# A change to a kernel

A Trainium2 kernel in raw Bass. Each change is traced through the code before it is run; then its result is given, and at the end why.

## The inputs

The reference program's inputs, by name, type and shape:

~~~text
L0_attn_a_x: float32 [4, 2048, 256]
L0_attn_a_Wq: float32 [256, 256]
L0_attn_a_bq: float32 [256]
L0_attn_a_Wk: float32 [256, 256]
L0_attn_a_bk: float32 [256]
L0_attn_a_Wv: float32 [256, 256]
L0_attn_a_bv: float32 [256]
L0_attn_a_Wo: float32 [256, 256]
L0_attn_a_bo: float32 [256]
L0_attn_b_W_KQV: float32 [768, 256]
L0_attn_b_W_O: float32 [256, 256]
L0_ffn_scores: float32 [1024, 8]
L0_ffn_expert_weights: float32 [1024, 2]
L0_ffn_expert_indices: int32 [1024, 2]
L0_ffn_w1: float32 [8, 256, 1024]
L0_ffn_w2: float32 [8, 1024, 256]
L0_ffn_bias: float32 [256]
~~~

## The kernel

This version passes the check below. Parts that the changes do not touch are left out, as marked.

~~~python
from contextlib import ExitStack
import numpy as np
import concourse.bass as bass
from concourse import mybir
F32 = mybir.dt.float32
BF16 = mybir.dt.bfloat16
I32 = mybir.dt.int32
ALU = mybir.AluOpType
ACT = mybir.ActivationFunctionType
AX_X = mybir.AxisListType.X
P = 128
B, L, D = 4, 2048, 256
H, DH = 16, 16
KD = D // P
TT = L // P
QW = 512
NQ = L // QW
E, FF, TOPK = 8, 1024, 2
# ... lines 19 to 24 stand in the diff
LOWEST = -3.0e38
SLOTS = 4
GROUP = 4
NPART = 6
Q_PARTS = (0, 0, 0, 1, 1, 2)
K_PARTS = (0, 1, 2, 0, 1, 0)
POS = 12
# ... lines 32 to 38 stand in the diff
HI_UNITS = sum(1 for qb, _, _ in UNIT if qb >= TT // 2)
LO, HI = -1, -2
LO_STEP, HI_STEP = 5, 32
FIRST_LO = next(n for n, x in enumerate(BLOCK) if x[0] == 1)
# ... lines 43 to 45 left out
FIRST_HI = 36
FIRST_STREAM = list(range(FIRST_HI)) + [HI] + list(range(FIRST_HI, UNITS))
ITEMS = UNITS + 2
MBANKS = 3
# ... lines 50 to 59 left out
def projections():
    seq = [("q", u) for u in range(2 * NQ)] + [("v", t) for t in range(TT // 2)]
    rest = [x for i in range(TT // 2) for x in (("v", TT // 2 + i), ("q", 2 * NQ + i))]
    done = 0
    for i, x in enumerate(rest):
        seq.append(x)
        while done < len(FIRST_STREAM) * (i + 1) // len(rest):
            seq.append(("m", done))
            done += 1
# ... lines 69 to 78 stand in the diff
        def sem(name):
            return ctx.enter_context(nc.semaphore(name))
        xb = sb("xb", [P, TT, D])
        xn = sb("xn", [P, TT, D])
        xT_f = sb("xT", [P, KD * L])
        parts_f = sb("parts", [P, 12 * L // 2])
        stack_f = sb("stacks", [P, 2 * SLOTS * L // 2])
        v_all = sb("v_all", [P, TT, D])
        v_head = sb("v_head", [P, 2, TT, 2 * DH])
        probs = sb("probs", [P, 8, QW])
# ... lines 89 to 92 left out
        cosb = sb("cosb", [P, L])
        sinb = sb("sinb", [P, L])
        fb_bc = sb("fb_bc", [P, D])
        bqk = sb("bqk", [P, 2, KD])
        identf = sb("identf", [P, P])
# ... lines 98 to 107 left out
        r1 = sb("r1", [P, TT])
        rstd = sb("rstd", [P, TT])
        part_max = sb("part_max", [P, TT, NQ])
        negmax = sb("negmax", [P, TT])
        cres = sb("cres", [P, 2, TT // 2])
        cpart = sb("cpart", [P, 2, 3, TT // 2], BF16)
        crow = sb("crow", [3 * TT // 2, 2, P], BF16)
# ... lines 115 to 135 stand in the diff
            return stacks[:, 2 * s, :]
        def k_stack(s):
            return stacks[:, 2 * s + 1, :]
        ps_s = ctx.enter_context(nc.psum_tensor("ps_s", [P, 3, QW], F32))
        ps_m = ctx.enter_context(nc.psum_tensor("ps_m", [P, MBANKS, QW], F32))
        ps_acc = ctx.enter_context(nc.psum_tensor("ps_acc", [P, QW], F32))
        ps_o = ctx.enter_context(nc.psum_tensor("ps_o", [P, QW], F32))
# ... lines 143 to 150 stand in the diff
        consts_in = sem("consts_in")
        weights_in = sem("weights_in")
        xb_in = sem("xb_in")
        xn_in = sem("xn_in")
        x_stored = sem("x_stored")
# ... lines 156 to 159 left out
        dve_step = sem("dve_step")
        pool_step = sem("pool_step")
# ... lines 162 to 164 left out
        xn_ready = sem("xn_ready")
        xn_turned = sem("xn_turned")
        xT_ready = sem("xT_ready")
        v_mm = sem("v_mm")
        v_ready = sem("v_ready")
        qk_mm = sem("qk_mm")
        rotated = sem("rotated")
        roped = sem("roped")
        part1_out = sem("part1_out")
        res_out = sem("res_out")
        part2_out = sem("part2_out")
        qk_split = sem("qk_split")
# ... lines 177 to 184 left out
        acc_out = sem("acc_out")
        sum_mm = sem("sum_mm")
# ... lines 187 to 189 left out
        o_norm = sem("o_norm")
        stack_free = sem("stack_free")
        ot_mm = sem("ot_mm")
        ot_out = sem("ot_out")
        y_mm = sem("y_mm")
        y_added = sem("y_added")
# ... lines 196 to 207 stand in the diff
        def upto(per, ly, b16, n, more=0):
            return b16 * per + (per * (ly * B * H + n) + more)
        def item_count(ly, hb, h, at):
            if h is None:
# ... lines 212 to 218 stand in the diff
            return ((res_out, rotated)[ly] if kind == "q" else v_ready,
                    b16 + (i + 1 if ly and kind == "q" else ly * B * TT + i + 1))
        block = ctx.enter_context(nc.Block())
        @block.sync
# ... lines 223 to 229 stand in the diff
            def weights(ly):
                w, w_o = ((w_a, wo_a), (w_b, wo_b))[ly]
                n = w.shape[1]
                sp.dma_start(wqkv[:, :, 0:n], w.rearrange("(k p) n -> p k n", p=P)).then_inc(weights_in, 16)
                sp.dma_start(wo[:, :, :], w_o.rearrange("(k p) n -> p k n", p=P)).then_inc(weights_in, 16)
                for s in range(SLOTS):
                    sp.dma_start(k_stack(s)[c_row[ly]:c_row[ly] + 3, :], ones_rows).then_inc(ones_in, 16)
            def load_stack(ly, b16, h):
                s = h % SLOTS
                half, r = h // 8, 16 * (h % 8)
                sp.wait_ge(stack_free, upto(1, ly, b16, h, 1))
                sp.sem_inc(passed, 1)
                if h % 8 == 0:
                    sp.wait_ge(qk_split, upto(1, ly, b16, 8 * half + 8))
                for stack, source, proj in ((q_stack(s), Q_PARTS, 0), (k_stack(s), K_PARTS, 1)):
                    for g, i in enumerate(source):
                        to = prod_row[ly] + 16 * g
                        sp.dma_start(stack[to:to + 16, :], part(proj, half, i)[r:r + 16, :]).then_inc(stack_in[s], 16)
                if ly == 0:
                    sp.dma_start(q_stack(s)[0:POS, :], q_pos[h]).then_inc(stack_in[s], 16)
                    sp.dma_start(k_stack(s)[0:POS, :], k_pos[h]).then_inc(stack_in[s], 16)
            def load_rows(ly, b16, h, g):
                s = h % SLOTS
                first = (TT // 2 * P, 0)[g]
                if g:
                    before = item_count(ly, b16, h, LO_STEP + 1 if h + 1 < H else 0)
                elif h == 0:
                    before = item_count(ly, b16, None, FIRST_HI)
                else:
                    before = item_count(ly, b16, h - 1, HI_STEP + 2)
                sp.wait_ge(item_used, before + 1)
                for i in range(3):
                    row = q_stack(s)[c_row[ly] + i:c_row[ly] + i + 1, first:first + TT // 2 * P]
                    sp.dma_start(row, crow[TT // 2 * i:TT // 2 * (i + 1), g, :]).then_inc(rows_in[g][s], 16)
# ... lines 264 to 274 stand in the diff
                x_from = (x_in, x_a)[ly]
                for h in range(3):
                    load_stack(ly, b16, h)
                load_rows(ly, b16, 0, 0)
                load_rows(ly, b16, 0, 1)
                sp.wait_ge(x_stored, b * 32 + (ly * stored + 1))
                sp.sem_inc(passed, 1)
                sp.dma_start(xb[:, :, :], rows_of(x_from, b)).then_inc(xb_in, 16)
                sp.wait_ge(xn_turned, turned(ly, b16, TT))
                sp.sem_inc(passed, 1)
                if last:
                    sp.dma_start(xn[:, 0:NFT, :], rows_of(x_raw, ROUTED, NFT)).then_inc(xn_in, 16)
                else:
                    sp.dma_start(xn[:, :, :], rows_of(x_from, b + 1)).then_inc(xn_in, 16)
                for h in range(H):
                    if h + 3 < H:
                        load_stack(ly, b16, h + 3)
                    if h + 1 < H:
                        load_rows(ly, b16, h + 1, 0)
# ... lines 294 to 299 stand in the diff
                sp.sem_inc(passed, 1)
                sp.dma_start(rows_of(x_raw, b, NFT), xb[:, 0:NFT, :]).then_inc(x_stored, 16)
                sp.wait_ge(x_staged, upto(1, ly, b16, TT))
                sp.sem_inc(passed, 1)
                sp.dma_start(rows_of((x_a, out)[ly], b), staged).then_inc(x_stored, 16)
            for ly in range(2):
                weights(ly)
                if ly == 0:
                    sp.dma_start(xn[:, :, :], rows_of(x_in, 0)).then_inc(xn_in, 16)
# ... lines 309 to 324 stand in the diff
                sp.wait_ge(x_stored, (ly + 1) * stored + 1)
        @block.gpsimd
# ... lines 327 to 334 stand in the diff
                pool.tensor_copy(v_head[:, slot, :, 0:DH], v_all[:, :, bass.ds(DH * h, DH)])\
                    .then_inc(v_head_ready, 1)
            def split_max(ly, hb, h, g):
                cols = (slice(TT // 2, TT), slice(0, TT // 2))[g]
                pool.wait_ge(m_ready, upto(2, ly, hb, h, g + 1))
                pool.sem_inc(passed, 1)
                pool.tensor_copy(cpart[:, g, 0, :], negmax[:, cols]).then_inc(pool_step, 1)
                pool.wait_ge(pool_step, upto(2 * per_group, ly, hb, h, steps + g * per_group + 1))
                pool.tensor_tensor(cres[:, g, :], negmax[:, cols], cpart[:, g, 0, :], ALU.subtract)\
                    .then_inc(pool_step, 1)
                pool.wait_ge(pool_step, upto(2 * per_group, ly, hb, h, steps + g * per_group + 2))
                pool.sem_inc(passed, 1)
                pool.tensor_copy(cpart[:, g, 1, :], cres[:, g, :]).then_inc(pool_step, 1)
                pool.wait_ge(pool_step, upto(2 * per_group, ly, hb, h, steps + g * per_group + 3))
                pool.tensor_tensor(cpart[:, g, 2, :], cres[:, g, :], cpart[:, g, 1, :], ALU.subtract)\
                    .then_inc(c_ready, 1)
            def head(ly, hb, h, slot, col_head):
# ... lines 352 to 394 stand in the diff
                for t in range(n):
                    act.wait_ge(xn_turned, turned(ly, b16, t + 1))
                    act.activation(xT[:, :, t * P:(t + 1) * P],
                                   ps_m[:, t % MBANKS, 0:D].rearrange("p (k n) -> p k n", k=KD), ACT.Copy)\
                        .then_inc(xT_ready, 1)
# ... lines 400 to 402 left out
            def acc_evac(ly, hb, h, qt):
                act.wait_ge(pv_mm, upto(GROUPS, ly, hb, h, {3: 4, 2: 7, 1: 9, 0: 10}[qt]))
                if qt == NQ - 1:
                    act.wait_ge(sum_mm, upto(1, ly, hb, h, 1))
                act.activation(acc_sb[:, qt, :], ps_acc[:, :], ACT.Copy).then_inc(acc_out, 1)
# ... lines 408 to 414 left out
            def head(ly, hb, h, j, more, after):
                for dh, n in steps_of(h):
                    if not dh or more:
                        exp_block(ly, hb, h + dh, (j + dh) % GROUP, n, False)
                    if not dh and n in ACC_STEP:
                        acc_evac(ly, hb, h, ACC_STEP[n])
                    if not more and not dh and n == 28:
                        std(after)
                    if dh and n == 3:
                        acc_evac(ly, hb, h, 0)
                    if dh and n == SUM_STEP + 1:
                        act.wait_ge(sum_mm, upto(1, ly, hb, h, 2))
                        act.activation(osum[:, :], ps_o[:, :], ACT.Copy).then_inc(sum_out, 1)
            def place(u, i):
                half, proj, n = u // 8, u // 4 % 2, u % 4
                return part(proj, half, i)[:, n * QW:(n + 1) * QW]
            def part1(ly, b16, u):
                half, proj = u // 8, u // 4 % 2
# ... lines 433 to 446 left out
            for ly in range(2):
# ... lines 448 to 455 left out
                with act.Fori(0, B) as b:
# ... lines 457 to 473 left out
                    act.wait_ge(qk_split, upto(1, ly, b16, TT))
                    for n in range(ROT):
                        exp_block(ly, b16, 0, 0, n, True)
                    with act.Fori(0, H // GROUP - 1) as i:
                        hb = b16 + GROUP * i
                        for j in range(GROUP):
                            head(ly, hb, j, j, True, None)
                    for j in range(GROUP):
                        h = H - GROUP + j
                        head(ly, b16, h, j, h + 1 < H, b + (ly * (B + 1) + 1))
                    for t in range(TT):
                        act.wait_ge(ot_mm, upto(1, ly, b16, t + 1))
# ... lines 486 to 508 stand in the diff
                    if t >= MBANKS:
                        pe.wait_ge(xT_ready, turned(ly, b16, t - MBANKS + 1))
                    for k in range(KD):
                        mm = pe.transpose(ps_m[:, t % MBANKS, k * P:(k + 1) * P], xn[:, t, k * P:(k + 1) * P],
                                          identf[:, :])
                    mm.then_inc(xn_turned, 1)
            def project(ly, b16, job):
                kind, i = JOBS[job]
# ... lines 517 to 519 left out
                if kind == "v":
                    to = ring(job * (1, 2)[ly])
                    for k in range(KD):
                        mm = pe.matmul(to[:, 0:D], xT[:, k, i * P:(i + 1) * P], wqkv[:, k, 2 * D:3 * D],
                                       start=(k == 0), stop=(k == KD - 1))
                    mm.then_inc(v_mm, 1)
                    return
                half, proj, n = i // 8, i // 4 % 2, i % 4
# ... lines 528 to 530 left out
                for bank, at in outs:
                    at += half * P
                    for k in range(KD):
                        mm = pe.matmul(ring(bank), wqkv[:, k, at:at + P], xT[:, k, n * QW:(n + 1) * QW],
                                       start=(k == 0), stop=(k == KD - 1))
                mm.then_inc(qk_mm, 1)
            def item(ly, hb, h, at, what, slot):
                before = item_count(ly, hb, h, at)
# ... lines 539 to 550 left out
                rows = c_row[ly]
# ... lines 552 to 620 left out
            def head(ly, hb, h, slot, more, more2):
                for dh, n in steps_of(h):
                    if not dh:
                        one_block(ly, hb, h, n, slot, more, False)
                        continue
                    if more:
                        one_block(ly, hb, h + 1, n, (slot + 1) % SLOTS, more2, False)
                    if 4 * (GROUPS - 1) + PV_LAG - BLOCKS == n:
                        times_v(ly, hb, h, GROUPS - 1, slot)
                    if n == SUM_STEP:
                        sum_up(ly, hb, h)
                    if n == TURN_STEP:
                        turn_sum(ly, hb, h)
            for ly in range(2):
# ... lines 635 to 637 left out
                with pe.Fori(0, B) as b:
# ... lines 639 to 658 left out
                    pe.wait_ge(o_norm, upto(1, ly, b16, H, 1))
                    for t in range(TT + 2):
                        if t < TT:
                            if t >= MBANKS:
                                pe.wait_ge(ot_out, upto(1, ly, b16, t - MBANKS + 1))
                            for k in range(KD):
                                mm = pe.transpose(ps_m[:, t % MBANKS, k * P:(k + 1) * P], oh[:, t, k * P:(k + 1) * P],
                                                  identf[:, :])
                            mm.then_inc(ot_mm, 1)
                        if t >= 2:
                            pe.wait_ge(ot_out, upto(1, ly, b16, t - 1))
                            if t - 2 >= 4:
                                pe.wait_ge(y_added, upto(1, ly, b16, t - 5))
                            for k in range(KD):
                                mm = pe.matmul(ring(t - 2)[:, 0:D], o_t[:, (t - 2) % 4, k * P:(k + 1) * P],
# ... lines 674 to 715 stand in the diff
                    return nth * ln_steps + (setup_steps + k)
                dve.wait_ge(xn_in, nth * 16 + 16)
                for t in range(TT):
                    mm = dve.bn_stats(stats[:, t, :], xn[:, t, :])
                mm.then_inc(dve_step, 1)
                dve.wait_ge(dve_step, base(1))
                dve.sem_inc(passed, 1)
                for t in range(TT):
                    mm = dve.bn_aggr(mv[:, t, :], stats[:, t, :])
                mm.then_inc(dve_step, 1)
                dve.wait_ge(dve_step, base(2))
                dve.tensor_scalar_add(vpe[:, :], mv[:, :, 1], EPS).then_inc(var_ready, 1)
                dve.wait_ge(sd_ready, nth + 1)
                dve.reciprocal(r0[:, :], sd[:, :]).then_inc(dve_step, 1)
                dve.wait_ge(dve_step, base(3))
                dve.tensor_tensor(r1[:, :], r0[:, :], r0[:, :], ALU.mult).then_inc(dve_step, 1)
                dve.wait_ge(dve_step, base(4))
                dve.tensor_tensor(r1[:, :], r1[:, :], vpe[:, :], ALU.mult).then_inc(dve_step, 1)
                dve.wait_ge(dve_step, base(5))
# ... lines 735 to 741 left out
            def use_item(ly, hb, h, at, what):
                before = item_count(ly, hb, h, at)
# ... lines 744 to 775 left out
            def head(ly, hb, h, more, more2, col, nth):
                if not more:
                    for n in range(ROT, BLOCKS):
                        beside(ly, hb, h, more, n)
                    norm(nth)
                for dh, n in steps_of(h):
                    if dh and more:
                        beside(ly, hb, h + 1, more2, n)
                    if not dh and more:
                        beside(ly, hb, h, more, n)
                normalise(ly, hb, h, col)
# ... lines 787 to 814 left out
            for ly in range(2):
                with dve.Fori(0, B) as b:
# ... lines 817 to 844 left out
                    dve.wait_ge(xb_in, 16 * (b + 1) + 16 * ly * (B + 1))
                    for t in range(TT + 1):
                        if t < TT:
                            dve.wait_ge(y_mm, upto(1, ly, b16, t + 1))
                            dve.tensor_tensor(xb[:, t, :], xb[:, t, :], ring(t)[:, 0:D], ALU.add)\
                                .then_inc(y_added, 1)
                        if ly == 0 and t >= 1:
# ... lines 852 to 872 stand in the diff
    from concourse.bass_utils import run_bass_kernel_spmd as run
    bf = ml_dtypes.bfloat16
    g = {k: np.asarray(v) for k, v in inputs.items()}
    x = np.roll(g["L0_attn_a_x"], ROUTED, axis=0).reshape(B * L, D)
    w_a = np.concatenate([g["L0_attn_a_Wq"].T, g["L0_attn_a_Wk"].T, g["L0_attn_a_Wv"].T], axis=1)
    kqv = g["L0_attn_b_W_KQV"]
    wk, wq, wv = kqv[0:D], kqv[D:2 * D], kqv[2 * D:]
    swap = np.arange(D) ^ 1
    w_b = np.concatenate([wq.T, wk.T, wv.T, wq[swap].T, wk[swap].T], axis=1)
    bqk = np.stack([g["L0_attn_a_bq"].reshape(KD, P).T, g["L0_attn_a_bk"].reshape(KD, P).T], axis=1)
# ... lines 883 to 886 left out
    cos_t = np.cos(freqs).astype(np.float32)[:, feat // 2].T
    sin_t = (np.sin(freqs).astype(np.float32)[:, feat // 2] * np.where(feat % 2, 1, -1)).T.astype(np.float32)
# ... lines 889 to 895 left out
    q_pos = np.zeros((H, POS, L), np.float32)
    k_pos = np.zeros((H, POS, L), np.float32)
# ... lines 898 to 903 left out
    eye = np.eye(P, dtype=np.float32)
# ... lines 905 to 912 left out
    def rows(v):
        return np.ascontiguousarray(np.broadcast_to(v[None, :], (P, D)))
    arrays = {
        "x_in": x, "w_a": w_a, "wo_a": g["L0_attn_a_Wo"].T, "bqk_a": bqk, "bv_a": rows(g["L0_attn_a_bv"]),
# ... lines 917 to 922 stand in the diff
    nc = bacc.Bacc("TRN2", target_bir_lowering=False, num_devices=1)
    aps, maps = {}, {}
    for name, a in arrays.items():
        a = np.ascontiguousarray(a)
        maps[name + "_dram"] = a
        aps[name] = nc.dram_tensor(name + "_dram", a.shape, mybir.dt.from_np(a.dtype), kind="ExternalInput").ap()
# ... lines 929 to 932 left out
    res = run(nc, [maps], core_ids=[0])
    return np.roll(res.results[0]["out_dram"].reshape(B, L, D), -ROUTED, axis=0)
~~~

## The check

Each version is built for the chip and then run in the instruction-level simulator with its race detector on. The run must end, and the outputs must be finite and agree with the reference within bounds. A version can fail by a data race, a semaphore race, a deadlock, NaN or inf, wrong values, a read of memory that it has not written, or a refusal by the build. The simulator fills memory that was never written with NaN and refuses most reads of bytes that still belong to an earlier tile.

## Change 1, to the kernel above

~~~diff
--- before.py
+++ after.py
@@ -19,6 +19,10 @@
 FT = 1024
 NFT = FT // P
 NF = FF // P
+ET = 2 * P
+ETILES = (FT * TOPK + E * (ET - 1)) // ET
+assert ETILES % 2
+J = NFT * TOPK
 ROUTED = 2
 EPS = 1e-5
 MASKED = -1e30
@@ -32,7 +36,7 @@
 UNITS = sum(4 * (qt + 1) for qt in range(NQ))
 BLOCKS = sum(4 * (qt + 1) for qt in range(NQ))
 LOADS = 2 * NPART
-CONSTS = 16 * 13
+CONSTS = 16 * 15
 BLOCK = [(qt, kb, max(0, P * (kb - 4 * qt))) for qt in reversed(range(NQ)) for kb in range(4 * qt + 4)]
 UNIT = [(qb, kc, QW if kc < qt else P * (qb - 4 * qt + 1))
         for qt in reversed(range(NQ)) for qb in range(4 * qt, 4 * qt + 4) for kc in range(qt + 1)]
@@ -69,10 +73,12 @@
     return seq
 PROJECTIONS = projections()
 JOBS = [x for x in PROJECTIONS if x[0] != "m"]
-def build(nc, x_in, w_a, wo_a, bqk_a, bv_a, bo_a, w_b, wo_b, cos_t, sin_t, q_pos, k_pos, ones_rows,
+def build(nc, x_in, w_a, wo_a, bqk_a, bv_a, bo_a, w_b, wo_b, tri_in, ramp_in, cos_t, sin_t, q_pos, k_pos, ones_rows,
           ident_in, mask_in, sel_in, e_w, e_idx, w1, w2, fbias, out):
     x_a = nc.dram_tensor("x_after_a", (B * L, D), F32, kind="Internal").ap()
     x_raw = nc.dram_tensor("x_before_ffn", (B * FT, D), F32, kind="Internal").ap()
+    xs = nc.dram_tensor("rows_by_expert", (ETILES * ET, D), F32, kind="Internal").ap()
+    ys = nc.dram_tensor("ffn_by_expert", (ETILES * ET, D), F32, kind="Internal").ap()
     with ExitStack() as ctx:
         def sb(name, shape, dt=F32):
             return ctx.enter_context(nc.sbuf_tensor(name, shape, dt))
@@ -115,21 +121,27 @@
         recip = sb("recip", [P, NQ, 4])
         ewt = sb("ewt", [P, NFT, TOPK])
         eix = sb("eix", [P, NFT, TOPK], I32)
-        eixf = sb("eixf", [P, NFT, TOPK])
-        wtok = sb("wtok", [P, E, NFT])
+        slot_of = sb("slot_of", [P, J], I32)
+        expert_of = sb("expert_of", [P, ETILES], I32)
         bv_bc, bo_bc = wqkv[:, 0, 3 * D:4 * D], wqkv[:, 0, 4 * D:5 * D]
         xT = xT_f[:, :].rearrange("p (k n) -> p k n", k=KD)
         oh = xT_f[:, :].rearrange("p (t d) -> p t d", d=D)
         parts = parts_f[:, :].bitcast(BF16).rearrange("p (a n) -> p a n", n=L)
         stacks = stack_f[:, :].bitcast(BF16).rearrange("p (a n) -> p a n", n=L)
         qf, res, rot1, rot2 = (probs[:, 2 * i:2 * i + 2, :] for i in range(4))
-        epick = probs[:, 0, 0:E * NFT * TOPK].rearrange("p (e t k) -> p e t k", e=E, t=NFT)
+        tri, all_ones = probs[:, 1, 0:P], probs[:, 1, P:2 * P]
+        choice = probs[:, 0, 0:J]
+        onehot, before, rank = (probs[:, 2 + i, 0:E * J].rearrange("p (e j) -> p e j", e=E) for i in range(3))
+        n_of, tiles_of, tiles_to, base_of = (probs[:, 5, i * E:(i + 1) * E] for i in range(4))
+        slot_f, expert_f, ramp = (probs[:, 6, i * J:i * J + n] for i, n in enumerate((J, ETILES, ETILES)))
         o_t = acc_sb[:, :, 0:D]
         staged = parts_f[:, 12 * L // 2 - TT * D:].rearrange("p (t d) -> p t d", d=D)
         w1_sb = stack_f[:, 0:2 * KD * FF].rearrange("p (s k f) -> p s k f", s=2, k=KD)
         w2_sb = stack_f[:, 2 * KD * FF:].rearrange("p (s f d) -> p s f d", s=2, f=NF)
-        hid = parts_f[:, 0:2 * NF * QW].rearrange("p (s f n) -> p s f n", s=2, f=NF)
-        facc = v_all[:, 0:NFT, :]
+        hid = parts_f[:, 0:NF * ET].rearrange("p (f n) -> p f n", f=NF)
+        xs_sb, xsT, ys_sb = (parts_f[:, NF * ET + i * 4 * D:NF * ET + (i + 1) * 4 * D]
+                             .rearrange("p (s c n) -> p s c n", s=2, c=2) for i in range(3))
+        picked = v_all
         def part(proj, half, i):
             return parts[:, (half * 2 + proj) * 3 + i, :]
         def q_stack(s):
@@ -143,8 +155,7 @@
         c_ps = [ps_m[:, i, 0:P // 2].bitcast(BF16) for i in range(MBANKS)]
         def ring(i):
             return (ps_s[:, 0, :], ps_s[:, 1, :], ps_s[:, 2, :], ps_acc[:, :])[i % 4]
-        def y_bank(t):
-            return (ps_m[:, 0, 0:D], ps_m[:, 1, 0:D], ps_m[:, 2, 0:D], ps_o[:, 0:D])[t]
+        y_bank = (ps_m[:, 2, 0:D], ps_o[:, 0:D])
         def s_bank(j, n):
             return (n + j) % 3, (1, 4, 4)[n] if j == 0 and n < 3 else 3
         passed = sem("passed")
@@ -196,12 +207,22 @@
         x_ready = sem("x_ready")
         x_staged = sem("x_staged")
         ffn_out = sem("ffn_out")
-        facc_zero = sem("facc_zero")
+        onehot_ready = sem("onehot_ready")
+        ranks_mm = sem("ranks_mm")
+        table_ready = sem("table_ready")
+        xs_zeroed = sem("xs_zeroed")
+        xs_scattered = sem("xs_scattered")
+        xs_in = [sem("xs_in0"), sem("xs_in1")]
+        xs_turned = sem("xs_turned")
+        xsT_ready = sem("xsT_ready")
+        ys_out = sem("ys_out")
+        ys_stored = [sem("ys_stored0"), sem("ys_stored1")]
+        picked_in = [sem("picked_in0"), sem("picked_in1")]
+        mixed = sem("mixed")
         ew_in = [sem("ew_in0"), sem("ew_in1")]
         h_mm = sem("h_mm")
         gelu_out = sem("gelu_out")
         fy_mm = sem("fy_mm")
-        fy_added = sem("fy_added")
         prod_row = (POS, 0)
         c_row = (POS + 16 * NPART, 16 * NPART)
         assert H == TT == 4 * NQ
@@ -212,7 +233,7 @@
                 return upto(ITEMS, ly, hb, 0, at)
             return upto(ITEMS, ly, hb, h, len(FIRST_STREAM) + at)
         def turned(ly, b16, n):
-            return b16 + (ly * (B * TT + NFT) + n)
+            return b16 + (ly * B * TT + n)
         def item_at(more, n):
             return sum(len(x) for x in stream(more)[:n])
         def freed(ly, b16, kind, i):
@@ -223,7 +244,7 @@
         def _(sp):
             for dst, src in ((identf[:, :], ident_in[0]), (identb[:, :], ident_in[1]), (mask[:, :], mask_in[0]), (early[:, :], mask_in[1]),
                              (sel[:, :], sel_in), (bv_bc, bv_a), (bo_bc, bo_a), (fb_bc[:, :], fbias),
-                             (bqk[:, :, :], bqk_a), (cosb[:, :], cos_t), (sinb[:, :], sin_t),
+                             (bqk[:, :, :], bqk_a), (tri, tri_in), (ramp, ramp_in), (cosb[:, :], cos_t), (sinb[:, :], sin_t),
                              (ewt[:, :, :], e_w.rearrange("(t p) k -> p t k", p=P)),
                              (eix[:, :, :], e_idx.rearrange("(t p) k -> p t k", p=P))):
                 sp.dma_start(dst, src).then_inc(consts_in, 16)
@@ -264,11 +285,24 @@
             def rows_of(x, b, n=TT):
                 return x.rearrange("(b t p) d -> p b t d", p=P, t=n)[:, bass.ds(b, 1), :, :]\
                     .rearrange("p o t d -> p (o t) d")
-            def expert_weights(e, s):
+            sp.wait_ge(pool_step, 3)
+            for i in range(2):
+                rows = slice(i * (ETILES * ET // 2), (i + 1) * (ETILES * ET // 2))
+                sp.dma_start(xs[rows, :].rearrange("(p t) d -> p (t d)", p=P), xT_f[:, 0:ETILES * ET // 2 // P * D])\
+                    .then_inc(xs_zeroed, 16)
+            def expert_weights(i, s):
+                e = sp.value_load(expert_of[0:1, bass.ds(i, 1)], min_val=0, max_val=E - 1)
                 sp.dma_start(w1_sb[:, s, :, :], w1[bass.ds(e, 1), :, :]
                              .rearrange("o (k p) f -> p (o k) f", p=P)).then_inc(ew_in[s], 16)
                 sp.dma_start(w2_sb[:, s, :, :], w2[bass.ds(e, 1), :, :]
                              .rearrange("o (f p) d -> p (o f) d", p=P)).then_inc(ew_in[s], 16)
+            def slots(x, i):
+                return x.rearrange("(i c p) d -> p i c d", p=P, c=2)[:, bass.ds(i, 1), :, :]\
+                    .rearrange("p o c d -> p (o c) d")
+            def store_ys(ly, i, s):
+                sp.wait_ge(ys_out, 2 * i + (ly * 2 * ETILES + 3))
+                sp.sem_inc(passed, 1)
+                sp.dma_start(slots(ys, i), ys_sb[:, s, :, :]).then_inc(ys_stored[s], 16)
             stored = 32 * B + 16
             def batch(ly, b, last):
                 b16 = b * TT
@@ -294,6 +328,7 @@
                         load_rows(ly, b16, h + 1, 1)
                 if last:
                     sp.wait_ge(stack_free, upto(1, ly, b16, H, SLOTS))
+                    sp.wait_ge(table_ready, 2)
                     expert_weights(0, 0)
                     expert_weights(1, 1)
                 sp.wait_ge((x_ready, y_added)[ly], upto(1, ly, b16, TT))
@@ -309,16 +344,26 @@
                 with sp.Fori(0, B - 1) as b:
                     batch(ly, b, False)
                 batch(ly, B - 1, True)
+                for s in range(2):
+                    if s == 0:
+                        sp.wait_ge(xs_scattered, (ly + 1) * 16 * J)
+                    sp.dma_start(xs_sb[:, s, :, :], slots(xs, s)).then_inc(xs_in[s], 16)
                 sp.wait_ge(x_stored, ly * stored + 32 * B + 1)
                 sp.dma_start(xb[:, 0:NFT, :], rows_of(x_raw, ROUTED, NFT)).then_inc(xb_in, 16)
                 if ly == 0:
-                    sp.wait_ge(xn_turned, B * TT + NFT)
                     sp.dma_start(xn[:, :, :], rows_of(x_a, 0)).then_inc(xn_in, 16)
-                with sp.Fori(1, E // 2) as ep:
+                def next_tile(i, s):
+                    sp.wait_ge(fy_mm, 2 * i + (ly * 2 * ETILES - 2))
+                    sp.sem_inc(passed, 1)
+                    sp.dma_start(xs_sb[:, s, :, :], slots(xs, i)).then_inc(xs_in[s], 16)
+                    expert_weights(i, s)
+                    store_ys(ly, i - 2, s)
+                with sp.Fori(1, ETILES // 2) as ip:
                     for s in range(2):
-                        sp.wait_ge(fy_mm, ly * E * NFT + ep * 2 * NFT + (s - 1) * NFT)
-                        sp.sem_inc(passed, 1)
-                        expert_weights(2 * ep + s, s)
+                        next_tile(2 * ip + s, s)
+                next_tile(ETILES - 1, 0)
+                store_ys(ly, ETILES - 2, 1)
+                store_ys(ly, ETILES - 1, 0)
                 sp.wait_ge(ffn_out, (ly + 1) * NFT)
                 to = (x_a, out)[ly][ROUTED * L:ROUTED * L + FT, :].rearrange("(t p) d -> p t d", p=P)
                 sp.dma_start(to, xb[:, 0:NFT, :]).then_inc(x_stored, 16)
@@ -327,8 +372,9 @@
         def _(pool):
             pool.memset(v_head[:, :, :, :], 1.0).then_inc(pool_step, 1)
             pool.memset(zeros[:, :], 0.0).then_inc(pool_step, 1)
-            pool.wait_ge(pool_step, 2)
-            steps = 2
+            pool.memset(xT_f[:, :], 0.0).then_inc(pool_step, 1)
+            pool.wait_ge(pool_step, 3)
+            steps = 3
             per_group = 3
             def copy_v_head(slot, h):
                 pool.sem_inc(passed, 1)
@@ -352,43 +398,51 @@
                 split_max(ly, hb, h, 0)
                 split_max(ly, hb, h, 1)
                 copy_v_head(slot, col_head)
+            def batch(ly, b, last):
+                b16 = b * TT
+                for u in range(4 * NQ):
+                    if ly:
+                        pool.wait_ge(rotated, b16 + (u + 1))
+                        if u >= 2:
+                            pool.wait_ge(res_out, upto(1, ly, b16, u - 1))
+                        pool.tensor_tensor(qf[:, u % 2, :], rot1[:, u % 2, :], rot2[:, u % 2, :], ALU.add)\
+                            .then_inc(roped, 1)
+                    else:
+                        half, proj, n = u // 8, u // 4 % 2, u % 4
+                        p2, p3 = (part(proj, half, i)[:, n * QW:(n + 1) * QW] for i in (1, 2))
+                        pool.wait_ge(part2_out, upto(1, ly, b16, u + 1))
+                        pool.tensor_tensor(p3, res[:, u % 2, :], p2, ALU.subtract).then_inc(qk_split, 1)
+                    if u == 13:
+                        split_max(ly, b16, 0, 0)
+                pool.wait_ge(v_ready, upto(1, ly, b16, TT))
+                copy_v_head(0, 0)
+                split_max(ly, b16, 0, 1)
+                with pool.Fori(0, (H - 2) // 2) as i:
+                    hb = b16 + 2 * i
+                    for j in range(2):
+                        head(ly, hb, j + 1, (j + 1) % 2, 2 * i + j + 1)
+                head(ly, b16, H - 1, (H - 1) % 2, H - 1)
+                if last:
+                    pool.wait_ge(table_ready, 2)
+                    pool.wait_ge(xs_zeroed, 32)
+                    pool.wait_ge(xn_ready, (ly + 1) * (B + 1) * TT)
+                    for j in range(J):
+                        pool.indirect_dma_start(xs[:, :], bass.IndirectOffsetOnAxis(ap=slot_of[:, j:j + 1], axis=0),
+                                                xn[:, j // TOPK, :], None).then_inc(xs_scattered, 16)
+                for t in range(TT):
+                    pool.wait_ge((x_ready, y_added)[ly], upto(1, ly, b16, t + 1))
+                    pool.tensor_tensor(staged[:, t, :], xb[:, t, :], fb_bc[:, :], ALU.add).then_inc(x_staged, 1)
             for ly in range(2):
-                with pool.Fori(0, B) as b:
-                    b16 = b * TT
-                    for u in range(4 * NQ):
-                        if ly:
-                            pool.wait_ge(rotated, b16 + (u + 1))
-                            if u >= 2:
-                                pool.wait_ge(res_out, upto(1, ly, b16, u - 1))
-                            pool.tensor_tensor(qf[:, u % 2, :], rot1[:, u % 2, :], rot2[:, u % 2, :], ALU.add)\
-                                .then_inc(roped, 1)
-                        else:
-                            half, proj, n = u // 8, u // 4 % 2, u % 4
-                            p2, p3 = (part(proj, half, i)[:, n * QW:(n + 1) * QW] for i in (1, 2))
-                            pool.wait_ge(part2_out, upto(1, ly, b16, u + 1))
-                            pool.tensor_tensor(p3, res[:, u % 2, :], p2, ALU.subtract).then_inc(qk_split, 1)
-                        if u == 13:
-                            split_max(ly, b16, 0, 0)
-                    pool.wait_ge(v_ready, upto(1, ly, b16, TT))
-                    copy_v_head(0, 0)
-                    split_max(ly, b16, 0, 1)
-                    with pool.Fori(0, (H - 2) // 2) as i:
-                        hb = b16 + 2 * i
-                        for j in range(2):
-                            head(ly, hb, j + 1, (j + 1) % 2, 2 * i + j + 1)
-                    head(ly, b16, H - 1, (H - 1) % 2, H - 1)
-                    for t in range(TT):
-                        pool.wait_ge((x_ready, y_added)[ly], upto(1, ly, b16, t + 1))
-                        pool.tensor_tensor(staged[:, t, :], xb[:, t, :], fb_bc[:, :], ALU.add).then_inc(x_staged, 1)
-                pool.wait_ge(xb_in, 16 * (ly + 1) * (B + 1))
-                done = steps + (ly + 1) * 2 * B * H * per_group
-                for t in range(NFT):
-                    pool.wait_ge(fy_added, (ly + 1) * E * NFT + 1)
-                    pool.tensor_tensor(xb[:, t, :], xb[:, t, :], facc[:, t, :], ALU.add).then_inc(pool_step, 1)
-                for t in range(NFT):
-                    pool.wait_ge(pool_step, done + t + 1)
-                    pool.tensor_tensor(xb[:, t, :], xb[:, t, :], fb_bc[:, :], ALU.add).then_inc(ffn_out, 1)
-                steps += NFT
+                with pool.Fori(0, B - 1) as b:
+                    batch(ly, b, False)
+                batch(ly, B - 1, True)
+                for s in range(2):
+                    pool.wait_ge(ys_stored[s], 16 + 16 * ((ETILES + 1 - s) // 2) * (ly + 1))
+                for j in range(J):
+                    j = j % NFT * TOPK + j // NFT
+                    pool.indirect_dma_start(picked[:, j, :], None, ys[:, :],
+                                            bass.IndirectOffsetOnAxis(ap=slot_of[:, j:j + 1], axis=0))\
+                        .then_inc(picked_in[j % TOPK], 16)
         @block.scalar
         def _(act):
             def turn_out(ly, b16, n):
@@ -486,23 +540,37 @@
                         if t >= 4:
                             act.wait_ge(y_mm, upto(1, ly, b16, t - 3))
                         act.activation(o_t[:, t % 4, :], ps_m[:, t % MBANKS, 0:D], ACT.Copy).then_inc(ot_out, 1)
-                turn_out(ly, B * TT, NFT)
                 if ly == 0:
                     std(B + 1)
-                with act.Fori(0, E // 2) as ep:
+                def turn_slots(i, s):
+                    act.wait_ge(xs_turned, i + (ly * ETILES + 1))
+                    act.activation(xsT[:, s, :, :], ps_m[:, s, :].rearrange("p (k n) -> p k n", k=KD), ACT.Copy)\
+                        .then_inc(xsT_ready, 1)
+                def hidden(i, s, more):
+                    for f in range(NF):
+                        act.wait_ge(h_mm, i * NF + (ly * ETILES * NF + f + 1))
+                        act.activation(hid[:, f, :], ring(f)[:, 0:ET], ACT.Gelu).then_inc(gelu_out, 1)
+                    if more:
+                        turn_slots(i + 1, 1 - s)
+                turn_slots(0, 0)
+                with act.Fori(0, ETILES // 2) as ip:
                     for s in range(2):
-                        for n in range(2):
-                            step = ep * 4 + (ly * E * 2 + 2 * s + n)
-                            for f in range(NF):
-                                act.wait_ge(h_mm, step * NF + f + 1)
-                                act.activation(hid[:, n, f, :], ring(f), ACT.Gelu).then_inc(gelu_out, 1)
+                        hidden(2 * ip + s, s, True)
+                hidden(ETILES - 1, 0, False)
         @block.tensor
         def _(pe):
             pe.wait_ge(consts_in, CONSTS)
             pe.wait_ge(pool_step, 2)
             pe.sem_inc(stack_free, SLOTS)
-            for done in (acc_out, sum_mm, o_norm, x_stored, fy_added):
+            for done in (acc_out, sum_mm, o_norm, x_stored, ys_out):
                 pe.sem_inc(done, 1)
+            for done in ys_stored:
+                pe.sem_inc(done, 16)
+            pe.wait_ge(onehot_ready, 3)
+            for i, w in enumerate((tri, all_ones)):
+                mm = pe.matmul(ps_o[:, i * P:(i + 1) * P], w, onehot.rearrange("p e j -> p (e j)"),
+                               start=True, stop=True)
+            mm.then_inc(ranks_mm, 1)
             def turn_xn(ly, b16, n):
                 for t in range(n):
                     pe.wait_ge(xn_ready, b16 + (ly * (B + 1) * TT + t + 1))
@@ -674,42 +742,84 @@
                                                wo[:, k, :], start=(k == 0), stop=(k == KD - 1))
                             mm.then_inc(y_mm, 1)
                     pe.wait_ge(y_added, upto(1, ly, b16, TT))
-                turn_xn(ly, B * TT, NFT)
-                pe.wait_ge(xT_ready, turned(ly, B * TT, NFT))
-                with pe.Fori(0, E // 2) as ep:
+                def turn_slots(i, s):
+                    pe.wait_ge(xs_in[s], (i - s) * 8 + (ly * 16 * ((ETILES + 1 - s) // 2) + 16))
+                    for k in range(KD):
+                        for c in range(2):
+                            mm = pe.transpose(ps_m[:, s, k * ET + c * P:k * ET + (c + 1) * P],
+                                              xs_sb[:, s, c, k * P:(k + 1) * P], identf[:, :])
+                    mm.then_inc(xs_turned, 1)
+                def expert_tile(i, s, more):
+                    pe.wait_ge(ew_in[s], (i - s) * 16 + (ly * 32 * ((ETILES + 1 - s) // 2) + 32))
+                    pe.wait_ge(xsT_ready, i + (ly * ETILES + 1))
+                    for f in range(NF):
+                        if f >= 4:
+                            pe.wait_ge(gelu_out, i * NF + (ly * ETILES * NF + f - 3))
+                        for k in range(KD):
+                            mm = pe.matmul(ring(f)[:, 0:ET], w1_sb[:, s, k, f * P:(f + 1) * P], xsT[:, s, k, :],
+                                           start=(k == 0), stop=(k == KD - 1))
+                        mm.then_inc(h_mm, 1)
+                    if more:
+                        turn_slots(i + 1, 1 - s)
+                    pe.wait_ge(ys_out, 2 * i + (ly * 2 * ETILES + 1))
+                    for c in range(2):
+                        for f in range(NF):
+                            if c == 0:
+                                pe.wait_ge(gelu_out, i * NF + (ly * ETILES * NF + f + 1))
+                            mm = pe.matmul(y_bank[c], hid[:, f, c * P:(c + 1) * P], w2_sb[:, s, f, :],
+                                           start=(f == 0), stop=(f == NF - 1))
+                        mm.then_inc(fy_mm, 1)
+                turn_slots(0, 0)
+                with pe.Fori(0, ETILES // 2) as ip:
                     for s in range(2):
-                        pe.wait_ge(ew_in[s], 32 * (ly * (E // 2) + ep + 1))
-                        for n in range(2):
-                            step = ep * 4 + (ly * E * 2 + 2 * s + n)
-                            for f in range(NF):
-                                if f >= 4:
-                                    pe.wait_ge(gelu_out, step * NF + f - 3)
-                                for k in range(KD):
-                                    mm = pe.matmul(ring(f), w1_sb[:, s, k, f * P:(f + 1) * P],
-                                                   xT[:, k, n * QW:(n + 1) * QW], start=(k == 0), stop=(k == KD - 1))
-                                mm.then_inc(h_mm, 1)
-                            pe.wait_ge(fy_added, step * 4 + 1)
-                            for t in range(4):
-                                for f in range(NF):
-                                    if t == 0:
-                                        pe.wait_ge(gelu_out, step * NF + f + 1)
-                                    mm = pe.matmul(y_bank(t), hid[:, n, f, t * P:(t + 1) * P],
-                                                   w2_sb[:, s, f, :], start=(f == 0), stop=(f == NF - 1))
-                                mm.then_inc(fy_mm, 1)
-                pe.wait_ge(fy_added, (ly + 1) * E * NFT + 1)
+                        expert_tile(2 * ip + s, s, True)
+                expert_tile(ETILES - 1, 0, False)
+                pe.wait_ge(ys_out, (ly + 1) * 2 * ETILES + 1)
         @block.vector
         def _(dve):
             dve.memset(part_max[:, :, :], LOWEST).then_inc(dve_step, 1)
             dve.wait_ge(consts_in, CONSTS)
-            dve.tensor_copy(eixf[:, :, :], eix[:, :, :]).then_inc(dve_step, 1)
-            dve.wait_ge(dve_step, 2)
+            count = 1
+            def done(ins):
+                nonlocal count
+                ins.then_inc(dve_step, 1)
+                count += 1
+                dve.wait_ge(dve_step, count)
+            done(dve.tensor_copy(choice, eix[:, :, :].rearrange("p t k -> p (t k)")))
+            dve.memset(all_ones, 1.0).then_inc(onehot_ready, 1)
+            dve.memset(before[:, :, 0], 0.0).then_inc(onehot_ready, 1)
             for e in range(E):
-                dve.scalar_tensor_tensor(out=epick[:, e, :, :], in0=eixf[:, :, :], scalar=float(e), in1=ewt[:, :, :],
-                                         op0=ALU.is_equal, op1=ALU.mult).then_inc(dve_step, 1)
-            dve.wait_ge(dve_step, 2 + E)
-            dve.tensor_tensor(wtok[:, :, :], epick[:, :, :, 0], epick[:, :, :, 1], ALU.add).then_inc(dve_step, 1)
-            dve.wait_ge(dve_step, 3 + E)
-            setup_steps = 3 + E
+                mm = dve.tensor_scalar(onehot[:, e, :], choice, float(e), 1.0, ALU.is_equal, ALU.mult)
+            mm.then_inc(onehot_ready, 1)
+            ranks = ps_o[:, 0:P].rearrange("p (e j) -> p e j", e=E)
+            totals = ps_o[:, P:2 * P].rearrange("p (e j) -> p e j", e=E)
+            dve.wait_ge(ranks_mm, 1)
+            for j in range(1, J):
+                done(dve.tensor_tensor(before[:, :, j], before[:, :, j - 1], totals[:, :, j - 1], ALU.add))
+            done(dve.tensor_tensor(n_of, before[:, :, J - 1], totals[:, :, J - 1], ALU.add))
+            done(dve.tensor_scalar(tiles_of, n_of, 0.0, 1.0, ALU.is_gt, ALU.mult))
+            for i in range(1, FT * TOPK // ET):
+                done(dve.scalar_tensor_tensor(out=tiles_of, in0=n_of, scalar=float(i * ET), in1=tiles_of,
+                                              op0=ALU.is_gt, op1=ALU.add))
+            done(dve.tensor_copy(tiles_to, tiles_of))
+            for e in range(1, E):
+                done(dve.tensor_tensor(tiles_to[:, e:e + 1], tiles_to[:, e - 1:e], tiles_of[:, e:e + 1], ALU.add))
+            done(dve.tensor_tensor(base_of, tiles_to, tiles_of, ALU.subtract))
+            done(dve.tensor_scalar(base_of, base_of, float(ET), 1.0, ALU.mult, ALU.mult))
+            done(dve.tensor_tensor(rank, ranks, before, ALU.add))
+            done(dve.tensor_tensor(rank, rank, base_of.rearrange("p (e o) -> p e o", o=1).broadcast_to([P, E, J]),
+                                   ALU.add))
+            done(dve.tensor_tensor(rank, rank, onehot, ALU.mult))
+            done(dve.tensor_reduce(slot_f, rank.rearrange("p e j -> p j e"), AX_X, ALU.add))
+            dve.tensor_copy(slot_of[:, :], slot_f).then_inc(table_ready, 1)
+            done(dve.memset(expert_f, 0.0))
+            for e in range(E):
+                done(dve.scalar_tensor_tensor(out=expert_f, in0=ramp, scalar=tiles_to[:, e:e + 1], in1=expert_f,
+                                              op0=ALU.is_ge, op1=ALU.add))
+            done(dve.tensor_scalar(expert_f, expert_f, float(E - 1), 1.0, ALU.min, ALU.mult))
+            dve.tensor_copy(expert_of[:, :], expert_f).then_inc(table_ready, 1)
+            dve.wait_ge(table_ready, 2)
+            setup_steps = count
             ln_steps = 6
             def norm(nth):
                 def base(k):
@@ -852,21 +962,28 @@
                             dve.wait_ge(y_added, upto(1, ly, b16, t))
                             dve.tensor_tensor(xb[:, t - 1, :], xb[:, t - 1, :], bo_bc, ALU.add)\
                                 .then_inc(x_ready, 1)
-                dve.memset(facc, 0.0).then_inc(facc_zero, 1)
-                dve.wait_ge(facc_zero, ly + 1)
                 if ly == 0:
                     norm(B + 1)
-                with dve.Fori(0, E // 2) as ep:
+                dve.wait_ge(xb_in, 16 * (ly + 1) * (B + 1))
+                for t in range(NFT):
+                    dve.tensor_tensor(xb[:, t, :], xb[:, t, :], fb_bc[:, :], ALU.add).then_inc(mixed, 1)
+                def ys_tile(i, s):
+                    for c in range(2):
+                        dve.wait_ge(fy_mm, 2 * i + (ly * 2 * ETILES + c + 1))
+                        if c == 0:
+                            dve.wait_ge(ys_stored[s], (i - s) * 8 + (ly * 16 * ((ETILES + 1 - s) // 2) + 16))
+                        dve.tensor_copy(ys_sb[:, s, c, :], y_bank[c]).then_inc(ys_out, 1)
+                with dve.Fori(0, ETILES // 2) as ip:
                     for s in range(2):
-                        for n in range(2):
-                            step = ep * 4 + (ly * E * 2 + 2 * s + n)
-                            for t in range(4):
-                                tile = 4 * n + t
-                                dve.wait_ge(fy_mm, step * 4 + t + 1)
-                                dve.scalar_tensor_tensor(out=facc[:, tile, :], in0=y_bank(t),
-                                                         scalar=wtok[:, bass.ds(2 * ep + s, 1), tile],
-                                                         in1=facc[:, tile, :], op0=ALU.mult, op1=ALU.add)\
-                                    .then_inc(fy_added, 1)
+                        ys_tile(2 * ip + s, s)
+                ys_tile(ETILES - 1, 0)
+                for k in range(TOPK):
+                    for t in range(NFT):
+                        dve.wait_ge(picked_in[k], 16 * NFT * (ly + 1))
+                        dve.wait_ge(mixed, ly * TOPK * NFT + k * NFT + t + 1)
+                        dve.scalar_tensor_tensor(out=xb[:, t, :], in0=picked[:, t * TOPK + k, :],
+                                                 scalar=ewt[:, t, k:k + 1], in1=xb[:, t, :],
+                                                 op0=ALU.mult, op1=ALU.add).then_inc((mixed, ffn_out)[k], 1)
 def kernel(**inputs):
     import ml_dtypes
     import concourse.bacc as bacc
@@ -917,6 +1034,8 @@
         "bo_a": rows(g["L0_attn_a_bo"]), "w_b": w_b, "wo_b": g["L0_attn_b_W_O"].T, "cos_t": cos_t, "sin_t": sin_t,
         "q_pos": q_pos.astype(bf), "k_pos": k_pos.astype(bf), "ones_rows": np.ones((3, L), bf),
         "ident_f": eye, "ident_b": eye.astype(bf), "late_keys": mask.astype(bf), "early_queries": early.astype(bf), "sel_in": sel,
+        "tri_in": np.triu(eye * 0 + 1, 1).astype(np.float32),
+        "ramp_in": np.ascontiguousarray(np.broadcast_to(np.arange(ETILES, dtype=np.float32), (P, ETILES))),
         "e_w": g["L0_ffn_expert_weights"], "e_idx": g["L0_ffn_expert_indices"],
         "w1": g["L0_ffn_w1"], "w2": g["L0_ffn_w2"], "fbias": rows(g["L0_ffn_bias"]),
     }
~~~

### Trace

1. Hunks in order.
 - Constants: ET=256, ETILES=(2048+8·255)//256=15 (odd), J=16, CONSTS=16·15.
 - `build`: DRAM `xs`, `ys` of 3840 rows; inputs `tri_in`, `ramp_in`.
 - SBUF: `slot_of`, `expert_of`; routing scratch in `probs`; `hid`, `xs_sb`, `xsT`, `ys_sb` in `parts_f`; `picked` = `v_all`.
 - PSUM: `y_bank` is `ps_m` bank 2 and `ps_o`.
 - Semaphores: twelve new names; `turned` loses NFT.
 - SP: zeroes `xs` from `xT_f`, loads weights by `value_load`, streams tiles.
 - Pool: third memset, scatter, gather. ACT and PE: FFN by slot tile. DVE: routing table, tile evacuation, mixing.

2. Constants and space. The `consts_in` loop names identf, identb, mask, early, sel, bv, bo, fb, bqk, tri, ramp, cos, sin, ewt, eix: 15 DMAs, so 240 is exact. In `parts_f` (12288 words), `hid` is 0–2047, `xs_sb` 2048–3071, `xsT` 3072–4095, `ys_sb` 4096–5119, `staged` 8192 up. No overlap. The new SBUF tensors replace larger ones.

3. Routing table. `tri` is 1 where column > row, so `tri.T @ onehot` counts earlier partitions, and `all_ones` gives totals. Both outputs sit in one `ps_o` bank in disjoint columns with no accumulation, so the second start flag clears bits but not data. `before[:, :, j]` is the prefix over j, starting from the zero memset. `tiles_of` is ceil(n/256), and its sum is at most 15. `expert_of` counts the e with i ≥ tiles_to[e], clamped to 7. Every dependent op passes through `done`; `count` covers the `part_max` memset (1) and each `dve_step` increment, so `setup_steps = count` matches. Each `tensor_tensor` has at most one PSUM input.

4. `probs` aliases. Could attention overwrite the table scratch early? DVE reaches `norm`, and hence `xn_ready`, only after `dve.wait_ge(table_ready, 2)`; projections need `xn_ready`. Closed.

5. Zeroing `xs`. Pool memsets `xT_f` (`pool_step` 3), SP waits 3, then issues two DMAs reading `xT_f[:, 0:3840]`. ACT later writes `xT`, the same bytes, after `xn_turned`. Only Pool waits on `xs_zeroed`, in the last batch. Memset before ACT's write holds: the first `xn` load is issued after SP's wait for 3, and ACT's write descends from `xn_in`. What about the DMAs' reads? The first `xn` load comes behind them on the same SP queue. All three transfers have slowest dimension 128, hence 16 engines. The Trainium skill's DMA page says that within one queue of one engine a later descriptor's completion guarantees that earlier ones have finished reading (not writing). `dve.wait_ge(xn_in, nth * 16 + 16)` therefore covers the reads on all 16 rings. This is a hardware order rather than a semaphore; whether the race detector credits it is unknown. This is the weakest place so far. The writes into `xs` are closed by `pool.wait_ge(xs_zeroed, 32)`.

6. Scatter. In the last batch Pool waits `table_ready` 2, `xs_zeroed` 32, and `xn_ready` 80 (layer 0) or 160 (layer 1). Norms 0–4 give 80, norms 5–9 give 160. Column j=2t+k uses `xn[:, j // TOPK, :]` with `slot_of[:, j:j+1]`; all rows differ. Each layer gives 16·16=256, which SP awaits before loading `xs_sb`. `xn` is reloaded after that wait too, which replaces the removed `xn_turned` wait.

7. `turned`. The FFN transposes of `xn` are gone from both PE and ACT, so `xn_turned` and `xT_ready` advance 64 per layer, as `b16 + ly*B*TT + n` says. `turn_xn` keeps (B+1)·TT for `xn_ready`, skipping the FFN norm.

8. SP tiles. Tiles 0 and 1 are loaded beforehand. `next_tile(2,0)` waits `fy_mm` ≥ 2, so tile 0 is finished; it loads `xs_sb` slot 0 and weights, then stores ys 0 after `ys_out` ≥ 3 (PE's initial 1 plus 2). Middle i=7: fy_mm ≥ 12, tile 5 done, store 5. Last: `next_tile(14,0)` stores 12, then stores 13 and 14. All 15 are stored. `ew_in` per layer: 8 tiles on slot 0, 7 on slot 1; PE's wait for i=2 is 64, for layer 1 i=0 it is 256+32=288. `xs_in` follows at half that.

9. PE and ACT. Does single `hid` race? ACT writes tile i+1 only after its `h_mm`, and PE issues those matmuls behind tile i's second matmuls; the skill's TensorE page says matmuls complete in program order. Closed. Ring banks 0–3 are reused after all 8 `gelu_out` of tile i are awaited in the c=0 loop. `turn_slots(i+1)` writes `ps_m` bank 1-s, last read for tile i-1, covered by `xsT_ready` ≥ i+1. `xsT` slot 1-s was last read by tile i-1 matmuls, before `h_mm` of tile i.

10. y banks. PE waits `ys_out` ≥ 2i+1 before tile i, so both earlier evacuations are done. The DVE read of bank 2 and the PE write of `ps_o` use different banks. DVE waits `ys_stored[s]` 16 for the first tile, 32 for i=2; SP issues store 0 in `next_tile(2,0)`, needing only tile 0's results. No cycle. Layer 1 starts at 16+128 on slot 0 and 16+112 on slot 1.

11. Gather and mixing. Pool waits for the exact totals of `ys_stored`. Eight gathers per k give 128. `mixed`: 8 bias adds and 8 for k=0 per layer; k=1 waits on 9–16, then raises `ffn_out` to 8. DVE's `xb_in` wait follows SP's xb load, which precedes the tile stream; that load needs `x_staged`, which Pool gives after the scatter. No deadlock.

12. Could layer 1 overwrite `picked` before the gathers land? The v evacuation is left out. PE reaches v after q units 0–7, whose ring reuse needs `rotated`; the `rotated` lines are left out, but the multiply reads PSUM and a table, which GpSimd cannot do and ACT's scale-and-bias form cannot express. If DVE does it, its program order puts it after mixing. `ys_sb` reuse is held by `roped` from Pool, issued after the `ys_stored` waits.

13. Pool batch split and `steps`. The body is the same for Fori(0,3) and b=3, apart from the scatter and its waits under `if last`. `steps` stays 3, and the FFN no longer raises `pool_step`, so layer 1's bases agree.

14. Weighing. No count, shape or cycle fails. The riskiest access is the DMA read of `xT_f` against ACT's write, closed by the `xn` load behind it on the same rings; a detector that ignores read order there would report a data race. Dynamic scatter rows, disjoint in fact, carry a smaller risk of the same kind. The forecast is a pass, with a data race as the main alternative.

Verdict before the run: it passes the check (chance of passing: 62 in 100).

### Result

The version passed the check.

## Why change 1 passed

A near version failed with a semaphore race:

~~~text
SemaphoreRace: DVE (I-18230) waits for semaphore $171 picked_in >= 16, which can be met by Pool (I-2760) (incremented it to 16) and also by Pool (I-2802) (incremented it to 240): on hardware the wait may pass after either.
~~~

From that version to this one:

~~~diff
--- before.py
+++ after.py
@@ -218,5 +218,5 @@
         ys_out = sem("ys_out")
         ys_stored = [sem("ys_stored0"), sem("ys_stored1")]
-        picked_in = sem("picked_in")
+        picked_in = [sem("picked_in0"), sem("picked_in1")]
         mixed = sem("mixed")
         ew_in = [sem("ew_in0"), sem("ew_in1")]
@@ -443,5 +443,5 @@
                     pool.indirect_dma_start(picked[:, j, :], None, ys[:, :],
                                             bass.IndirectOffsetOnAxis(ap=slot_of[:, j:j + 1], axis=0))\
-                        .then_inc(picked_in, 16)
+                        .then_inc(picked_in[j % TOPK], 16)
         @block.scalar
         def _(act):
@@ -980,5 +980,5 @@
                 for k in range(TOPK):
                     for t in range(NFT):
-                        dve.wait_ge(picked_in, 16 * (ly * J + k * NFT + t + 1))
+                        dve.wait_ge(picked_in[k], 16 * NFT * (ly + 1))
                         dve.wait_ge(mixed, ly * TOPK * NFT + k * NFT + t + 1)
                         dve.scalar_tensor_tensor(out=xb[:, t, :], in0=picked[:, t * TOPK + k, :],
~~~

The riskiest place is DVE's wait for sixteen gathers that Pool issues with no wait between them. The near version raised one `picked_in` for all of them and let DVE wait on prefixes, `16 * (ly * J + k * NFT + t + 1)`. Its first value, 16, is the message's ">= 16". The message says Pool I-2760 could meet it (count 16) and so could I-2802 (count 240, the fifteenth sixteen), so the count did not name the gather whose rows `picked[:, t * TOPK + k, :]` were about to be read.

The passing version uses `picked_in[j % TOPK]` and waits for `16 * NFT * (ly + 1)`: 128 in layer 0, 256 in layer 1. Each semaphore gets eight increments of 16 per layer, so the wait needs all eight, whatever their order. Layer 1's gathers sit behind Pool's waits for layer 1's `ys_stored` totals, so they cannot help to fill 128.

The rule comes from the message and from the Trainium skill's DMA page: DMAs in flight that share a semaphore can satisfy a partial count before the intended one has landed. A wait for the whole sum is unambiguous. The near version on a chip: not run.

The trace in hindsight. Step 11 decided it with "Eight gathers per k give 128", but never said that DVE waits for the whole 128 nor why a partial count would fail; the riskiest access was put elsewhere, on `xT_f`.

Step 3 is false in "Every dependent op passes through `done`": the `onehot` writes and the `before` memset are ordered by `onehot_ready` and then `ranks_mm`, and the two table copies by `table_ready`. The ordering still holds.

The result settles that the checker reported nothing on the `xT_f` reads of step 5 or the dynamic scatter rows of step 14; it settles nothing about the chip. Step 12 rested on left-out `rotated` lines and an inference about which engine multiplies.

To carry over. When several indirect DMAs are in flight on one semaphore, check that each wait counts every increment that is ordered neither after the wait nor after the increments that it counts; a per-transfer prefix count needs its own semaphore or an order between the transfers.
